# A change to a kernel

A Trainium2 kernel in raw Bass. Each change is traced through the code before it is run; then its result is given, and at the end why.

## The inputs

From the reference program:

~~~python
kernel_name = 'mk_decoder_postln_d1_seqx_r4_331bc4'
~~~

The reference program's inputs, by name, type and shape:

~~~text
x: float32 [16, 112, 1024]
ctx_4096: float32 [16, 375, 1024]
L0_attn_Wqkv: float32 [1024, 768]
L0_attn_bqkv: float32 [768]
L0_attn_Wo: float32 [256, 1024]
L0_attn_bo: float32 [1024]
L0_xattn_Wq: float32 [1024, 1024]
L0_xattn_bq: float32 [1024]
L0_xattn_Wk: float32 [1024, 1024]
L0_xattn_bk: float32 [1024]
L0_ffn_gate_qweight: int32 [128, 2752]
L0_ffn_gate_scales: float32 [8, 2752]
L0_ffn_gate_qzeros: int32 [8, 344]
L0_ffn_gate_g_idx: int32 [1024]
L0_ffn_up_qweight: int32 [128, 2752]
L0_ffn_up_scales: float32 [8, 2752]
L0_ffn_up_qzeros: int32 [8, 344]
L0_ffn_up_g_idx: int32 [1024]
L0_ffn_down_qweight: int32 [344, 1024]
L0_ffn_down_scales: float32 [21, 1024]
L0_ffn_down_qzeros: int32 [21, 128]
L0_ffn_down_g_idx: int32 [2752]
~~~

## The kernel

This version passes the check below. Parts that the changes do not touch are left out, as marked.

~~~python
from contextlib import ExitStack
import numpy as np
import concourse.bass as bass
from concourse import mybir
F32 = mybir.dt.float32
F16 = mybir.dt.float16
BF16 = mybir.dt.bfloat16
I32 = mybir.dt.int32
U32 = mybir.dt.uint32
ALU = mybir.AluOpType
ACT = mybir.ActivationFunctionType
AX = mybir.AxisListType
RMAX = bass.bass_isa.ReduceOp.max
P = 128
EPS = 1e-5
PASSES = ((0, 0), (0, 1), (1, 0))
def decoder_layer(nc, t_in, out):
    x_d, ctx_d = t_in["x"], t_in["ctx_4096"]
    NB, S, D = x_d.shape
    CTX = ctx_d.shape[1]
# ... lines 21 to 24 left out
    KC = D // P
    HC = HD // P
    GB = 4
    NG = NB // GB
    TG = GB * S
    NT = NB * S
# ... lines 31 to 34 left out
    HALF = 512
    CP = [min(P, CTX - c * P) for c in range(-(-CTX // P))]
    CC = len(CP)
# ... lines 38 to 42 left out
    x2_d = nc.dram_tensor("x2_scratch", (NT, D), F32).ap()
# ... lines 44 to 49 left out
    with ExitStack() as ctx:
        def sem(name):
            return ctx.enter_context(nc.semaphore(name))
        def sb(name, shape, dt):
            return ctx.enter_context(nc.sbuf_tensor(name, shape, dt))
        ARENA = 203 * 1024
        arena = sb("arena", [P, ARENA // 4], F32)
        def carve(byte, shape, dt):
            size = {F32: 4, I32: 4, U32: 4, F16: 2, BF16: 2}[dt]
            n = int(np.prod(shape)) * size
            assert byte % 4 == 0 and n % 4 == 0 and byte + n <= ARENA, (byte, n)
            v = arena[:, byte // 4:(byte + n) // 4]
            if dt is not F32:
                v = v.bitcast(dt)
            if len(shape) == 2:
                v = v.rearrange("p (a b) -> p a b", b=shape[1])
            elif len(shape) == 3:
                v = v.rearrange("p (a b c) -> p a b c", b=shape[1], c=shape[2])
            elif len(shape) == 4:
                v = v.rearrange("p (a b c d) -> p a b c d", b=shape[1], c=shape[2], d=shape[3])
            return v
# ... lines 71 to 75 left out
        at_yo = at_xt + KC * TG * 4
        at_gt = at_yo + 2 * D * 4
# ... lines 78 to 84 stand in the diff
        wq = [carve(at_x2t + KC * D * 4 + i * KC * P * 4, [KC, P], F32) for i in range(2)]
        sel = [carve(at_tab + m * 4 * P, [2, P], BF16) for m in range(2)]
# ... lines 87 to 91 left out
        x1p = carve(at_tab + 28 * P + 2 * D, [2, 2, D], F16)
        assert at_tab + 28 * P + 10 * D + 8 * S <= at_rest
        yo = carve(at_yo, [2, D], F32)
        xtp = carve(at_xt, [2, KC, TG], F16)
        gtp = carve(at_gt, [2, KC, TG], F16)
        acc_u = carve(at_ctxt, [D], F32)
        part = carve(at_ctxt + 4 * D, [D], F32)
# ... lines 99 to 102 left out
        otp = carve(at_gt + (2 * HC + 2) * TG * 4, [2, HC, TG], F16)
        m32 = carve(at_m - 8 * D, [KC, D], F32)
        mp = carve(at_m, [KC, 2, D], F16)
        wqkv = carve(at_m - 2 * 3 * HD * 4, [KC, 3 * HD], F32)
        wqp = carve(at_m, [KC, 2, 3 * HD], F16)
        wo = carve(at_xs, [HC, D], F32)
        wop = carve(at_m + KC * 3 * HD * 4, [HC, 2, D], F16)
        xs = carve(at_ctx, [GB, D], F32)
        v_sb = carve(at_ctx + GB * D * 4, [GB, HD], F32)
        bo_b = carve(at_ctx + (GB + 1) * D * 4, [D], F32)
        vb_b = carve(at_ctx + (GB + 2) * D * 4, [HD], F32)
# ... lines 114 to 121 stand in the diff
        idx_b = carve(at_tmp, [2, D], BF16)
        idx_w = carve(at_tmp + 4 * D, [FF], BF16)
        assert at_tmp + 4 * D + 2 * FF <= at_ctxt
# ... lines 125 to 145 left out
        wd = carve(at_rest, [NI, 2, D], F16)
        at_b = at_rest + NI * 2 * D * 2
        wgu = [[carve(at_b + ((1 - s) * 2 + m) * 4 * D, [2, KC, P], F16) for m in range(2)] for s in range(2)]
# ... lines 149 to 154 left out
        h_st = carve(at_b, [2, NT], F16)
# ... lines 156 to 160 left out
        ht = [carve(at_c + 8 * D + i * NI * 4 * P, [NI, 2, P], F16) for i in range(2)]
        assert NI * 4 * P <= 12 * D
        xf = [carve(at_x2t + i * D * 4, [D], F32) for i in range(2)]
# ... lines 164 to 170 stand in the diff
        def col(name, n=1):
            used[0] += n
# ... lines 173 to 186 left out
        cmx, cm1, pwc = col("cmx", CC + 1), col("cm1"), col("pwc")
        fc, il, ia = col("fc", GB), col("il", GB), col("ia", GB)
# ... lines 189 to 191 left out
        xmx, xmr, pwx, fx, abv, pwb, fo, ko, kq = [col(a) for a in ("xmx", "xmr", "pwx", "fx", "abv", "pwb", "fo", "ko", "kq")]
        assert used[0] <= 192, used[0]
# ... lines 194 to 204 stand in the diff
        s_w0 = sem("wqkv_low_chunks_in"); s_w1 = sem("wqkv_high_chunks_in"); s_wo = sem("wo_in")
        s_bias = sem("biases_in"); s_bo = sem("bo_in")
        s_xs = [sem(f"xs_in{b}") for b in range(GB)]
        s_xr = [sem(f"residual_in{i}") for i in range(2)]
        s_yout = [sem(f"rows_out{i}") for i in range(2)]
# ... lines 210 to 218 left out
        s_ch = sem("ctx_hi_ready"); s_cl = sem("ctx_lo_ready"); s_cm = sem("ctx_max_ready")
        s_cr = sem("ctx_max_rows_in_psum"); s_cs = sem("ctx_max_step"); s_cf = sem("ctx_factor_step"); s_ixo = sem("safe_indices_out")
# ... lines 221 to 227 stand in the diff
        s_mx = sem("max_ready"); s_nm = sem("neg_max_ready"); s_exp = sem("exp_done")
        s_rc = sem("recip_ready"); s_p = sem("probs_ready"); s_pt = sem("probsT_in_psum")
# ... lines 230 to 233 left out
        s_rstd = sem("rstd_ready"); s_n = sem("rows_normalised")
        s_wk = sem("wk_in"); s_wq = [sem(f"wq_in{i}") for i in range(2)]
        s_m = sem("m_in_psum"); s_me = sem("m_copied"); s_v2 = sem("v2_in_psum"); s_v2e = sem("v2_copied")
# ... lines 237 to 243 stand in the diff
        s_ex3 = sem("exp3_done"); s_rc3 = sem("recip3_ready")
        s_pt3 = sem("p3T_in_psum"); s_ph = sem("p3T_hi_ready"); s_pl = sem("p3T_lo_ready")
        s_at = sem("attended_in_psum")
        s_y3 = sem("sum3_ready"); s_hi = sem("x2_hi_ready"); s_lo = sem("x2_lo_ready")
# ... lines 248 to 260 left out
        def rows(ap, n):
            return ap[bass.ds(n * S, S), :]
        x_rows = x_d.rearrange("b s d -> (b s) d")
        NLN = 2 * NB
# ... lines 265 to 273 left out
        def known(n, limit):
            return isinstance(n, int) and n < limit
# ... lines 276 to 285 left out
        def _(dve):
            for i in range(2):
                dve.sem_inc(s_yout[i], 16)
                dve.sem_inc(s_x2t[i], 16)
                dve.sem_inc(s_x1o[i], 16)
                dve.sem_inc(s_ho[i], 32)
                dve.sem_inc(s_fin[i], 16)
            dve.sem_inc(s_hf, 2)
            dve.sem_inc(s_hl, 1)
            dve.sem_inc(s_hh, 1)
            def norm_stats(y, k, summed, first):
                n = y.shape[0]
                for h in range(2):
                    dve.wait_ge(summed, first + h)
                    dve.bn_stats(st[0:n, 6 * h:6 * h + 6], y[:, h * HALF:(h + 1) * HALF]).then_inc(s_st, 1)
                dve.wait_ge(s_st, 2 * k + 2)
                dve.sem_inc(s_seen, 1)
# ... lines 303 to 305 left out
            def x1_lo(n, b):
                dve.wait_ge(s_x1h, n + 1)
                dve.scalar_tensor_tensor(x1p[0:S, b % 2, 1, :], yo[0:S, b % 2, :], XS, x1p[0:S, b % 2, 0, :],
                                         ALU.mult, ALU.subtract).then_inc(s_x1l, 1)
            def norm_apply(y, k, done):
                n = y.shape[0]
                dve.wait_ge(s_rstd, k + 1)
                dve.tensor_scalar(y, y, mv[0:n, 0:1], rstd[0:n, :], ALU.subtract, ALU.mult).then_inc(done, 1)
            def x_lo(g, places):
                for k in places:
                    c = KC - 1 - k
                    dve.wait_ge(s_xh, KC * g + k + 1)
                    dve.scalar_tensor_tensor(xtp[:, 1, c, :], bk[xt_bank[k % 4]][:, 0:TG], fx, xtp[:, 0, c, :],
                                             ALU.mult, ALU.subtract).then_inc(s_xl, 1)
# ... lines 320 to 346 left out
            def self_attention(g, more, beside=()):
# ... lines 348 to 377 left out
                for c in range(HC):
                    dve.wait_ge(s_oh, HC * g + c + 1)
                    dve.scalar_tensor_tensor(otp[:, 1, c, :], bk[3 - c][:, 0:TG], fo, otp[:, 0, c, :], ALU.mult,
                                             ALU.subtract).then_inc(s_ol, 1)
# ... lines 382 to 387 left out
                for b in range(GB):
                    n = g * GB + b
                    dve.wait_ge(s_xb, n + 1)
                    dve.wait_ge(s_yout[b % 2], 16 * (2 * g + b // 2 + 1))
# ... lines 392 to 407 left out
            def table_rows():
# ... lines 409 to 419 left out
                dve.wait_ge(s_const, 4)
# ... lines 421 to 492 left out
            def wo_split():
# ... lines 494 to 500 left out
                for c in range(HC):
                    dve.wait_ge(s_woh, c + 1)
                    dve.scalar_tensor_tensor(wop[:, c, 1, :], wo[:, c, :], fww[:, 1:2], wop[:, c, 0, :], ALU.mult,
                                             ALU.subtract).then_inc(s_wol, 1)
# ... lines 505 to 517 left out
            for k in range(KC):
                c = KC - 1 - k
                dve.wait_ge(s_wph, k + 1)
                dve.scalar_tensor_tensor(wqp[:, c, 1, :], wqkv[:, c, :], fww[:, 0:1], wqp[:, c, 0, :], ALU.mult,
                                         ALU.subtract).then_inc(s_wpl, 1)
# ... lines 523 to 534 left out
            def row_term(n, b):
                dve.wait_ge(s_xr3[b % 2], slot_fills(n, b))
                dve.wait_ge(s_yout[b % 2], 16 * NB // 2 + slot_fills(n, b))
                if not known(n, 2):
                    dve.wait_ge(s_lo, n - 1)
                dve.tensor_tensor_reduce(yo[0:S, b % 2, :], xr3[0:S, b % 2, :], u_b[0:S, :], 1.0, 0.0,
                                         ALU.mult, ALU.add, rr[0:S, b:b + 1]).then_inc(s_re, 1)
            def softmax_in(n, b):
# ... lines 543 to 545 left out
                dve.wait_ge(s_l, n + 1)
                dve.wait_ge(s_rb, n + 1)
                dve.tensor_scalar(sp_[0:S, 0:CTX], bk[5][0:S, 0:CTX], il[0:S, b:b + 1], rr[0:S, b:b + 1],
# ... lines 549 to 558 stand in the diff
                                        apply_absolute_value=True)
                if c == CC - 1:
# ... lines 561 to 563 left out
            def context_largest(n):
                dve.wait_ge(s_cr, n + 1)
                dve.tensor_reduce(pwc, rows_of_max[0 if known(n, 2) else 1], AX.X, ALU.max).then_inc(s_cf, 1)
            def context_factor(n, b, undo=True):
                k = [1]
                def step(ins):
                    ins.then_inc(s_cf, 1)
                    k[0] += 1
                    dve.wait_ge(s_cf, 4 * n + k[0])
                dve.wait_ge(s_cf, 4 * n + 1)
# ... lines 574 to 576 left out
                dve.tensor_scalar(ia[:, b:b + 1], pwc, 2.0 ** -14 / XS, None, ALU.mult)
                step(dve.reciprocal(fc[:, b:b + 1], pwc))
# ... lines 579 to 586 stand in the diff
                    ins = dve.scalar_tensor_tensor(pt3[0:CP[c], 1, c, :], bk[4][0:CP[c], c * P:c * P + S], XS,
                                                   pt3[0:CP[c], 0, c, :], ALU.mult, ALU.subtract)
                ins.then_inc(s_pl, 1)
            def x2_lo(n, b):
                dve.wait_ge(s_hi, n + 1)
                dve.scalar_tensor_tensor(x2p[0:S, b % 2, 1, :].rearrange("p (c q) -> p c q", c=KC),
                                         yo[0:S, b % 2, :].rearrange("p (q c) -> p c q", c=KC), XS,
                                         x2p[0:S, b % 2, 0, :].rearrange("p (c q) -> p c q", c=KC),
                                         ALU.mult, ALU.subtract).then_inc(s_lo, 1)
            def add_attended(n, b):
                y = yo[0:S, b % 2, :]
# ... lines 598 to 603 left out
                for h in range(2):
                    cols = slice(h * HALF, (h + 1) * HALF)
                    dve.wait_ge(s_at, 2 * n + h + 1)
                    dve.scalar_tensor_tensor(y[:, cols], bk[6 + h][0:S, :], rc3[0:S, b:b + 1],
                                             xr3[0:S, b % 2, cols], ALU.mult, ALU.add).then_inc(s_y3, 1)
            def normalise(n, b, beside=None):
                y = yo[0:S, b % 2, :]
                norm_stats(y, NB + n, s_y3, 2 * n + 1)
                if beside is not None:
                    context_max(beside, 0)
                norm_apply(y, NB + n, s_n)
            def cross_attention(g, more):
                for b, n, has in batches(g, more):
                    softmax_in(n, b)
                    if not known(n, 1):
# ... lines 619 to 626 stand in the diff
                    if has(2):
                        context_max(n + 2, 2)
                    if not known(n, 1):
                        x2_lo(n - 1, b + 1)
                    add_attended(n, b)
                    if has(2):
                        context_largest(n + 2)
                        context_factor(n + 2, (b + 2) % GB)
                    if has(2):
                        context_lo(n + 2, (b + 2) % GB, 0)
                    if has(1):
                        row_term(n + 1, (b + 1) % GB)
                    if has(2):
                        context_lo(n + 2, (b + 2) % GB, 1)
                    if has(2):
# ... lines 642 to 647 left out
            def largest_of_m(lo, hi, to):
                dve.wait_ge(s_me, 2 + hi)
# ... lines 650 to 655 stand in the diff
                context_max(0, c)
            context_largest(0)
            context_factor(0, 0, False)
            largest_of_m(0, 5, 0)
            for c in range(CC):
                context_lo(0, 0, c)
            for c in range(CC):
# ... lines 663 to 667 left out
            dve.wait_ge(s_v2e, 1)
# ... lines 669 to 680 left out
            dve.tensor_scalar(il[:, 0:1], ia[:, 0:1], ig, XS * 2.0 ** 14, ALU.mult, ALU.mult)
            for c in reversed(range(KC)):
# ... lines 683 to 689 stand in the diff
            for c in range(CC):
                context_lo(1, 1, c)
# ... lines 692 to 697 left out
            def dequant(q, kind, s, e):
# ... lines 699 to 719 left out
                dve.tensor_tensor(w, w.bitcast(U32), zeros, ALU.subtract).then_inc(s_dq, 1)
                dve.wait_ge(s_dq, 2 * q + 2)
                dve.tensor_tensor(w, w, scales, ALU.mult).then_inc(s_wf, 1)
            def hidden(i, t):
# ... lines 724 to 739 left out
                dve.tensor_tensor(h_st[0:n, 1, cols], h_f[0:n, :], h_st[0:n, 0, cols], ALU.subtract).then_inc(s_hl, 1)
# ... lines 741 to 762 left out
            with dve.Fori(0, TT // 2) as e:
                for s in range(2):
# ... lines 765 to 767 left out
                    for c in range(2):
                        cols = slice(c * HALF, (c + 1) * HALF)
# ... lines 770 to 775 left out
        def _(pool):
            pool.memset(ident[:], 1.0).then_inc(s_cc, 1)
            pool.memset(mhalf, -0.5).then_inc(s_const, 1)
            pool.iota(rowid.bitcast(I32), pattern=[[0, 1]], base=0, channel_multiplier=1).then_inc(s_const, 1)
            pool.memset(ones[:], 1.0).then_inc(s_const, 1)
# ... lines 781 to 788 stand in the diff
            def x_largest(g):
                pool.wait_ge(s_xm, g + 1)
                pool.sem_inc(s_seen2, 1)
# ... lines 792 to 795 left out
            def self_attention(g, more, largest=True):
                if more and largest:
                    x_largest(g + 1)
                for b in range(GB):
                    if b + 1 < GB:
                        add_bo(g, b + 1)
                    elif more:
# ... lines 803 to 826 left out
            def m_chunk(e, i):
# ... lines 828 to 841 left out
                pool.sem_inc(s_seen2, 1)
# ... lines 843 to 845 left out
            def g_lo(k, y, q):
                t = slice(q * 2 * S, (q + 1) * 2 * S)
                pool.wait_ge(s_ge, k + 1)
                pool.tensor_tensor(gtp[:, 1, y, t], g_f, gtp[:, 0, y, t], ALU.subtract).then_inc(s_gl, 1)
# ... lines 850 to 864 left out
            def low_part(q, dst, kind):
# ... lines 866 to 869 left out
                pool.tensor_tensor(dst[1], src, dst[0], ALU.subtract).then_inc(s_wl, 1)
# ... lines 871 to 886 left out
        def _(act):
            act.sem_inc(s_me, 2)
            def x_hi(g, places):
                for k in places:
                    act.wait_ge(s_xt, KC * g + k + 1)
                    act.activation(xtp[:, 0, KC - 1 - k, :], bk[xt_bank[k % 4]][:, 0:TG], ACT.Identity, scale=fx).then_inc(s_xh, 1)
            def x1_hi(n, b, filled):
                act.wait_ge(s_n, n + 1)
                act.wait_ge(s_x1o[b % 2], 16 * filled)
                act.activation(x1p[0:S, b % 2, 0, :], yo[0:S, b % 2, :], ACT.Identity, scale=XS).then_inc(s_x1h, 1)
            def self_attention(g, more):
# ... lines 898 to 904 left out
                if known(g, 1):
                    act.wait_ge(s_wf1, T["fwo"])
                    for c in range(HC):
                        act.activation(wop[:, c, 0, :], wo[:, c, :], ACT.Identity, scale=fww[:, 1:2]).then_inc(s_woh, 1)
# ... lines 909 to 915 left out
                for c in range(HC):
                    act.wait_ge(s_o, HC * g + c + 1)
                    act.activation(otp[:, 0, c, :], bk[3 - c][:, 0:TG], ACT.Identity, scale=fo).then_inc(s_oh, 1)
# ... lines 919 to 925 left out
            for k in range(KC):
# ... lines 927 to 929 left out
                act.activation(wqp[:, c, 0, :], wqkv[:, c, :], ACT.Identity, scale=fww[:, 0:1]).then_inc(s_wph, 1)
# ... lines 931 to 936 left out
            def m_chunk(e, i, more):
# ... lines 938 to 941 left out
                act.activation(m32[:, bass.ds(2 * e + i, 1), :].rearrange("p a b -> p (a b)"),
                               psum[:, i * 1024:(i + 1) * 1024], ACT.Identity).then_inc(s_me, 1)
            def g_out(k, y, q):
                act.wait_ge(s_g, k + 1)
                act.activation(gtp[:, 0, y, q * 2 * S:(q + 1) * 2 * S], bk[2 + y % 2][:, 0:2 * S], ACT.Identity,
                               scale=kg, bias=v2s[:, y:y + 1])
                if not known(k, 1):
# ... lines 949 to 962 stand in the diff
                act.wait_ge(s_x2t[b % 2], 16 * filled)
                act.activation(x2p[0:S, b % 2, 0, :].rearrange("p (c q) -> p c q", c=KC),
                               yo[0:S, b % 2, :].rearrange("p (q c) -> p c q", c=KC), ACT.Identity,
                               scale=XS).then_inc(s_hi, 1)
            def probs_hi(n):
                act.wait_ge(s_pt3, n + 1)
                for c in range(CC):
                    ins = act.activation(pt3[0:CP[c], 0, c, :], bk[4][0:CP[c], c * P:c * P + S], ACT.Identity, scale=XS)
# ... lines 971 to 990 stand in the diff
                        act.wait_ge(s_at, 2 * n + 2)
# ... lines 992 to 994 left out
                    if has(2):
                        context_hi(n + 2, (b + 2) % GB, 2)
            x1_hi(NB - 1, GB - 1, NB // 2)
# ... lines 998 to 1001 left out
            for c in range(CC):
                context_hi(0, 0, c)
            m_chunk(KC // 2 - 1, 1, False)
# ... lines 1005 to 1018 stand in the diff
            for y in range(KC):
# ... lines 1020 to 1022 left out
                if y < CC:
# ... lines 1024 to 1028 left out
            def high_part(q, dst, kind):
                act.wait_ge(s_wf, q + 1)
                if kind == 2:
                    for i in range(2):
                        act.wait_ge(s_x2t[i], 16 * (NB // 2 + 1))
# ... lines 1034 to 1036 left out
                act.activation(dst, src, ACT.Identity).then_inc(s_wh, 1)
            def hidden(i, t):
# ... lines 1039 to 1043 left out
                if joint:
                    act.activation(up_c[0:n, :], bk[t % 2][P - n:P, 0:TG], ACT.Identity).then_inc(s_uo, 1)
# ... lines 1046 to 1048 left out
                act.activation(h_st[0:n, 0, t * TG:(t + 1) * TG], h_f[0:n, :], ACT.Identity).then_inc(s_hh, 1)
# ... lines 1050 to 1071 left out
        def _(pe):
            def transposed_rows(g, places):
                for k in places:
# ... lines 1075 to 1079 left out
                    for b in range(GB):
                        mm = pe.transpose(bk[xt_bank[k % 4]][:, b * S:(b + 1) * S], xs[0:S, b, KC - 1 - k::KC],
                                          ident[0:S, 0:S])
                    mm.then_inc(s_xt, 1)
            def product(out, pairs, last=None):
                for k, (a, r) in enumerate(pairs):
                    mm = pe.matmul(out, a, r, start=(k == 0), stop=(k == len(pairs) - 1))
                return mm
            pe.wait_ge(s_const, 4)
            def self_attention(g, more):
                pe.wait_ge(s_xl, KC * (g + 1))
                if known(g, 1):
                    for c in reversed(range(KC)):
                        pe.wait_ge(s_wpl, KC - c)
                        for f in range(2):
                            for w, a in PASSES:
                                mm = pe.matmul(bk[2 + f][:, 0:TG], wqp[:, c, w, f * P:(f + 1) * P], xtp[:, a, c, :],
                                               start=(c == KC - 1 and (w, a) == PASSES[0]),
                                               stop=(c == 0 and (w, a) == PASSES[-1]))
                            if c == 0:
                                mm.then_inc(s_qk, 1)
# ... lines 1101 to 1113 left out
                for b in range(GB):
                    t = slice(b * S, (b + 1) * S)
                    mm = product(bk[2][0:S, t], [(qkt[:, c, t], qkt[:, HC + c, t]) for c in range(HC)])
                mm.then_inc(s_s, 1)
                for b in range(1, GB):
                    mm = v_rows(b)
                    if b % 2:
                        mm.then_inc(s_v, 1)
                pe.wait_ge(s_p, g + 1)
                pe.wait_ge(s_ve, 2 * g + 1)
                for b in range(GB):
                    mm = pe.transpose(bk[4][0:S, b * S:(b + 1) * S], pr[0:S, b, :], ident[0:S, 0:S])
                mm.then_inc(s_pt, 1)
# ... lines 1127 to 1130 left out
                for c in range(HC):
                    for b in range(GB):
                        mm = product(bk[3 - c][:, b * S:(b + 1) * S],
                                     [(v_sb[0:S, b, c * P:(c + 1) * P], pt[0:S, b, :])])
                    mm.then_inc(s_o, 1)
# ... lines 1136 to 1155 left out
            def m_chunk(e, i):
                pe.wait_ge(s_wq[i], 16 * (e + 1))
                pe.wait_ge(s_me, 2 * e + i + 1)
                for h in range(2):
                    mm = product(bk[2 * i + h], [(wq[i][:, c, :], wk[:, c, h * HALF:(h + 1) * HALF])
                                                 for c in range(KC)])
                mm.then_inc(s_m, 1)
            def largest_of_context(n):
                pe.wait_ge(s_cm, n + 1)
                pe.matmul(rows_of_max[0 if known(n, 2) else 1], cm1[:, 0:1].to_broadcast([P, P]), ident[:],
# ... lines 1166 to 1172 left out
            pe.wait_ge(s_cf, 1)
# ... lines 1174 to 1180 left out
            for h in range(2):
                mm = pe.matmul(psum[0:S, 2048 + h * HALF:2048 + (h + 1) * HALF], ones[:].to_broadcast([P, S]),
                               acc_u[:, h * HALF:(h + 1) * HALF], start=True, stop=True)
            mm.then_inc(s_ub, 1)
            def g_chunk(y, q):
# ... lines 1186 to 1217 stand in the diff
                for r in range(CC):
                    mm = pe.transpose(bk[4][0:CP[r], r * P:r * P + S], sp_[0:S, r * P:r * P + CP[r]],
                                      ident[0:S, 0:S])
# ... lines 1221 to 1233 stand in the diff
                    if has(2):
                        pe.wait_ge(s_ge, KC + 4 * n - 1)
# ... lines 1236 to 1254 stand in the diff
                        largest_of_context(n + 2)
# ... lines 1256 to 1263 stand in the diff
                for y in range(2):
                    for w, a in PASSES:
                        mm = pe.matmul(bk[2 + y][:, 0:2 * S], mp[:, c, w, y * P:(y + 1) * P], xtp[:, a, c, 0:2 * S],
                                       start=(c == KC - 1 and (w, a) == PASSES[0]),
                                       stop=(c == 0 and (w, a) == PASSES[-1]))
                    if c == 0:
                        mm.then_inc(s_g, 1)
# ... lines 1271 to 1281 left out
            def gather_strips(q, pieces):
                free_banks(q)
                for j in range(8):
# ... lines 1285 to 1287 left out
                    for m, table, lo, hi in pieces:
# ... lines 1289 to 1292 left out
                        mm = pe.matmul(to, sel[m][rows_, k, :], of, start=True, stop=True)
                mm.then_inc(s_ga, 1)
# ... lines 1295 to 1300 left out
            def gather_down(q, i):
                pe.wait_ge(s_sc, 16 * (i + 1))
                free_banks(q)
                for h in range(2):
                    for k, base in enumerate((2048, 3072)):
                        rows_ = slice(64 * k, 64 * k + 64)
                        mm = pe.matmul(psum[:, base + h * HALF:base + (h + 1) * HALF], selc[rows_, :],
                                       tab_d[rows_, h * HALF:(h + 1) * HALF], start=True, stop=True)
                mm.then_inc(s_ga, 1)
            def chunk(i, s, e, more):
                pe.wait_ge(s_wl, 3 * i + 1)
                last, joint = known(i, NI) and i == NI - 2, is_last(i)
                for t in range(4):
                    cols = slice(t * TG, (t + 1) * TG)
                    if t == 3:
                        for k in range(2):
                            pe.wait_ge(s_x2t[k], 16 * (NB // 2 + 1))
# ... lines 1318 to 1332 left out
            pe.wait_ge(s_y3, 2 * NB)
# ... lines 1334 to 1337 left out
            for i in range(2):
                pe.wait_ge(s_x2t[i], 16 * (NB // 2 - 1))
# ... lines 1340 to 1364 left out
        def _(sp):
            wqkv_v = t_in["L0_attn_Wqkv"].rearrange("(p c) f -> p c f", c=KC)
            for b in range(GB):
                sp.dma_start(xs[0:S, b, :], rows(x_rows, b)).then_inc(s_xs[b], 16)
# ... lines 1369 to 1374 left out
            for m, name in enumerate(("gate", "up", "down")):
# ... lines 1376 to 1378 left out
                index = t_in[f"L0_ffn_{name}_g_idx"]
                if m < 2:
                    sp.dma_start(qz[0][64 * m:64 * m + 64, :], zeros.rearrange("(p c) -> p c", p=64)).then_inc(s_tin[0], 16)
                    sp.dma_start(x_int[0][:, m * KC:(m + 1) * KC], index.rearrange("(p c) -> p c", p=P)).then_inc(s_tin[0], 16)
                else:
                    sp.dma_start(qz[1], zeros.rearrange("(p c) -> p c", p=P)).then_inc(s_tin[0], 16)
                    sp.dma_start(x_int[1][0:64, :], index.rearrange("(p c) -> p c", p=64)).then_inc(s_tin[0], 16)
            sp.dma_start(wo, t_in["L0_attn_Wo"].rearrange("(c p) n -> p c n", p=P)).then_inc(s_wo, 16)
            sp.dma_start(bo_b, t_in["L0_attn_bo"].partition_broadcast(P)).then_inc(s_bo, 16)
            for n in range(2):
                sp.dma_start(xr[0:S, n, :], rows(x_rows, n)).then_inc(s_xr[n], 16)
# ... lines 1390 to 1395 left out
            def load_group(g):
                sp.wait_ge(s_xt, KC * g)
                for b in range(GB):
                    sp.dma_start(xs[0:S, b, :], rows(x_rows, g * GB + b)).then_inc(s_xs[b], 16)
            def store_parts(n, s):
                sp.wait_ge(s_x1l, n + 1)
                sp.dma_start(rows(x1p_d, n), x1p[0:S, s, :, :].rearrange("p l d -> p (l d)")).then_inc(s_x1o[s], 16)
            def load_x1t(m, b):
                sp.dma_start_transpose(xtp.rearrange("p l k t -> p (l k) t")[:, :, b * S:(b + 1) * S],
                                       rows(x1p_d, m)).then_inc(s_x1t[b // 2], 16)
            def self_attention(g, rows_next, more):
                if rows_next:
                    load_group(g + 2)
                for b in range(GB):
                    if more or b + 2 < GB:
                        sp.wait_ge(s_y, 2 * (g * GB + b + 1))
                        sp.dma_start(xr[0:S, b % 2, :], rows(x_rows, g * GB + b + 2)).then_inc(s_xr[b % 2], 16)
                    sp.wait_ge(s_n, g * GB + b + 1)
                    sp.dma_start(rows(x1_d, g * GB + b), yo[0:S, b % 2, :]).then_inc(s_yout[b % 2], 16)
# ... lines 1415 to 1450 left out
            for i in range(2):
                sp.wait_ge(s_yout[i], 16 * (NB // 2 + 1))
            def load_residual(n, b):
                sp.dma_start(xr3[0:S, b % 2, :], rows(x1_d, n)).then_inc(s_xr3[b % 2], 16)
            ctx_rows = ctx_d.rearrange("b s d -> (b s) d")
            def load_ctx(n, c):
                base = n * CTX + c * P
                if c < CC - 1:
                    sp.dma_start(cx[:, c, :], ctx_rows[bass.ds(base, P), :]).then_inc(s_cx[c], 16)
                    return
                even = CP[c] // 16 * 16
                sp.dma_start(cx[0:even, c, :], ctx_rows[bass.ds(base, even), :]).then_inc(s_cx[c], 16)
                sp.dma_start(cx[even:CP[c], c, :], ctx_rows[bass.ds(base + even, CP[c] - even), :]).then_inc(s_cx[c], 16)
            def next_ctx(n):
                for c in range(CC):
                    if not (isinstance(n, int) and n == 0):
                        sp.wait_ge(s_cl, CC * (n - 1) + c + 1)
                    load_ctx(n, c)
            next_ctx(0)
            store_parts(NB - 1, (NB - 1) % 2)
# ... lines 1471 to 1475 left out
            for i in range(2):
# ... lines 1477 to 1484 stand in the diff
                                       x2p[0:S, s, :, :].rearrange("p l d -> p (l d)")).then_inc(s_x2t[s], 16)
            def cross_attention(g, loop):
                for b in range(GB):
                    n = g * GB + b
                    if loop and b % 2 == 0:
# ... lines 1490 to 1508 stand in the diff
                    sp.dma_start(to, t_in[f"L0_ffn_{name}_qweight"][:, bass.ds(i * P, w)].bitcast(
                        U32)).then_inc(s_qw[s], 16)
                for r in range(4):
                    for lo, hi in ((0, 3 * GU), (3 * GU, 4 * GU)):
                        at = 0 if lo == 0 else P
                        sp.dma_start(tabc[s][32 * r + lo:32 * r + hi, :, at:at + w],
                                     tabr_d[:, lo:hi, bass.ds(i * P, w)].rearrange("m g c -> g m c")).then_inc(s_tc[s], 16)
# ... lines 1516 to 1529 left out
            def chunk(i, s, w_down, w_next):
# ... lines 1531 to 1535 left out
                if w_next:
                    load_chunk(i + 2, s, w_next)
                if isinstance(i, int) and i == NI - 1:
                    load_first_tile()
                for u in range(2):
# ... lines 1541 to 1545 left out
                                     h_st[:, l, u * NT // 2:(u + 1) * NT // 2].rearrange("p (t c) -> p t c", c=P)
                                     ).then_inc(s_ho[u], 16)
# ... lines 1548 to 1555 stand in the diff
                    chunk(2 * e + s, s, P, P)
            chunk(NI - 4, 0, P, P)
# ... lines 1558 to 1569 left out
            def load_x2(tile, s):
                sp.dma_start(xf[s], x2_d[bass.ds(tile * P, P), :]).then_inc(s_xf[s], 16)
# ... lines 1572 to 1593 left out
def kernel(**inputs):
# ... lines 1595 to 1600 left out
    for name in _INS:
        a = _np.ascontiguousarray(inputs[name])
        arrays[f"in_{name}"] = a
        t_in[name] = nc.dram_tensor(f"in_{name}", a.shape, _mybir.dt.from_np(a.dtype), kind="ExternalInput").ap()
# ... lines 1605 to 1608 left out
~~~

## The check

Each version is built for the chip and then run in the instruction-level simulator with its race detector on. The run must end, and the outputs must be finite and agree with the reference within bounds. A version can fail by a data race, a semaphore race, a deadlock, NaN or inf, wrong values, a read of memory that it has not written, or a refusal by the build. The simulator fills memory that was never written with NaN and refuses most reads of bytes that still belong to an earlier tile.

## Change 1, to the kernel above

~~~diff
--- before.py
+++ after.py
@@ -78,7 +78,8 @@
         at_m = at_gt + KC * TG * 4
         at_ctx = at_m + KC * D * 4
         at_ctxt = at_ctx + 3 * CC * D * 4
-        at_pt3 = at_ctxt + KC * CTX * 4
+        CTXP = CC * P
+        at_pt3 = at_ctxt + KC * CTXP * 4
         at_ub = at_pt3 + CC * S * 4
         x2t = carve(at_x2t, [2, KC, NT], F16)
         wk = carve(at_x2t, [KC, D], F32)
@@ -114,8 +115,8 @@
         xr = carve(at_ctxt, [2, D], F32)
         x2p = carve(at_xs, [2, 2, D], F16)
         cx = carve(at_ctx, [CC, D], F32)
-        cxp = [carve(at_ctx + (1 + i) * CC * D * 4, [2, CC, D], F16) for i in range(2)]
-        cxt = carve(at_ctxt, [2, KC, CTX], F16)
+        cxp = [carve(at_ctx + (1 + i) * CC * D * 4, [CC, 2, D], F16) for i in range(2)]
+        cxt = carve(at_ctxt, [2, KC, CTXP], F16)
         pt3 = carve(at_pt3, [2, CC, S], F16)
         u_b = carve(at_ub, [D], F32)
         at_tmp = at_ctx + (GB + 2) * D * 4 + HD * 4
@@ -164,7 +165,6 @@
         yf = [carve(at_x2t + (2 + i) * D * 4, [D], F32) for i in range(2)]
         ident = sb("ident", [P, P], F32)
         ones = sb("ones", [P, 1], F32)
-        ident_h = sb("ident_f16", [P, P], F16)
         sp_ = sb("logits", [P, CTX + 1], F32)
         small = sb("small", [P, 192], F32)
         used = [0]
@@ -194,11 +194,7 @@
         psum = ctx.enter_context(nc.psum_tensor("psum", [P, 8 * 512], F32))
         bk = [psum[:, i * 512:(i + 1) * 512] for i in range(8)]
         rows_of_max = (bk[7][:, 0:P], bk[2][:, 0:P])
-        bkh = [b.bitcast(F16).rearrange("p (l c) -> p l c", l=2) for b in bk]
         xt_bank = (0, 1, 6, 7)
-        ct_bank = (0, 1, 6, 7)
-        CT_ACT, CT_DVE = (0, 1, 2, 3, 4, 6), (5, 7)
-        NA, ND = len(CT_ACT), len(CT_DVE)
         LOW = 1e-25
         LOW1 = 1e-18
         s_const = sem("constants"); s_cc = sem("constant_step")
@@ -221,7 +217,7 @@
         s_sc = sem("down_selection_in"); s_selo = sem("down_selection_out")
         s_ub = sem("u_rows_in_psum"); s_pv = sem("bqbk_parts"); s_pu = sem("bqWk_parts"); s_uc = sem("Wqbk_parts")
         s_mm = sem("m_max_step"); s_mf = sem("m_max_all"); s_fs = sem("m_factor_step"); s_mh = sem("m_hi_ready")
-        s_ml = sem("m_lo_ready"); s_gl = sem("g_lo_ready"); s_ih = sem("f16_identity"); s_seen2 = sem("wait_seen")
+        s_ml = sem("m_lo_ready"); s_gl = sem("g_lo_ready"); s_seen2 = sem("wait_seen")
         s_ube = sem("u_rows_copied")
         s_qk = sem("qk_in_psum"); s_qke = sem("qk_copied")
         s_s = sem("scores_in_psum"); s_v = sem("v_in_psum"); s_ve = sem("v_copied")
@@ -237,7 +233,7 @@
         s_tin = [sem(f"table_input{i}_in") for i in range(3)]; s_t = sem("table_step"); s_amx = sem("scale_max_all")
         s_tabo = sem("tables_out")
         s_cx = [sem(f"ctx_chunk{c}_in") for c in range(CC)]
-        s_ct = sem("ctxT_in_psum"); s_cta = sem("ctxT_even_copied"); s_ctd = sem("ctxT_odd_copied")
+        s_ct = sem("ctxT_in")
         s_g = sem("g_in_psum"); s_ge = sem("g_copied"); s_re = sem("row_term_ready")
         s_l = sem("logits_in_psum"); s_le = sem("logits_copied"); s_rb = sem("row_term_with_biases")
         s_lm = sem("logit_max")
@@ -549,10 +545,6 @@
                                   ALU.mult, ALU.add).then_inc(s_le, 1)
                 dve.wait_ge(s_le, n + 1)
                 dve.tensor_reduce(nm3[0:S, :], sp_[0:S, 0:CTX], AX.X, ALU.max, negate=True).then_inc(s_lm, 1)
-            def context_t(n):
-                for c in CT_DVE:
-                    dve.wait_ge(s_ct, KC * n + c + 1)
-                    dve.tensor_copy(cxt[:, :, c, :], bkh[ct_bank[c % 4]][:, :, 0:CTX]).then_inc(s_ctd, 1)
             def context_max(n, c):
                 dve.wait_ge(s_cx[c], chunk_in(n, c))
                 ins = dve.tensor_reduce(cmx[0:CP[c], c:c + 1], cx[0:CP[c], c, :], AX.X, ALU.max,
@@ -579,8 +571,8 @@
                 step(dve.tensor_scalar(fc[:, b:b + 1], fc[:, b:b + 1], 2.0 ** 14, None, ALU.mult))
             def context_lo(n, b, c):
                 dve.wait_ge(s_ch, CC * n + c + 1)
-                dve.scalar_tensor_tensor(cxp[b % 2][0:CP[c], 1, c, :], cx[0:CP[c], c, :], fc[0:CP[c], b:b + 1],
-                                         cxp[b % 2][0:CP[c], 0, c, :], ALU.mult, ALU.subtract).then_inc(s_cl, 1)
+                dve.scalar_tensor_tensor(cxp[b % 2][0:CP[c], c, 1, :], cx[0:CP[c], c, :], fc[0:CP[c], b:b + 1],
+                                         cxp[b % 2][0:CP[c], c, 0, :], ALU.mult, ALU.subtract).then_inc(s_cl, 1)
             def probs_lo(n):
                 dve.wait_ge(s_ph, n + 1)
                 for c in range(CC):
@@ -619,8 +611,6 @@
                         normalise(n - 1, (b + 1) % 2, n + 2 if has(2) else None)
                     else:
                         context_max(n + 2, 0)
-                    if has(1):
-                        context_t(n + 1)
                     if has(2):
                         context_max(n + 2, 1)
                     probs_lo(n)
@@ -650,6 +640,8 @@
                 factor_step(dve.tensor_reduce(mgp[:, to:to + 1], m32[:, lo:hi, :].rearrange("p a b -> p (a b)"), AX.X,
                                               ALU.max, apply_absolute_value=True))
             x1_lo(NB - 1, GB - 1)
+            for i in range(2):
+                dve.memset(cxp[i][96:P, CC - 1, :, :], 0.0)
             factor_step(dve.memset(cmx, 0.0))
             factor_step(dve.memset(cmx[:, CC:], LOW))
             for c in range(CC):
@@ -683,7 +675,6 @@
                 dve.wait_ge(s_mh, KC - c)
                 dve.scalar_tensor_tensor(mp[:, c, 1, :], m32[:, c, :], fm, mp[:, c, 0, :], ALU.mult,
                                          ALU.subtract).then_inc(s_ml, 1)
-            context_t(0)
             dve.wait_ge(s_ub, 1)
             dve.tensor_copy(u_b[0:S, :], psum[0:S, 2048:3072]).then_inc(s_ube, 1)
             context_factor(1, 1)
@@ -781,8 +772,6 @@
             pool.wait_ge(s_cc, 1)
             pool.affine_select(out=ident[:], in_=ident[:], compare_op=ALU.is_equal, fill=0.0, base=0,
                                pattern=[[-1, P]], channel_multiplier=1).then_inc(s_const, 1)
-            pool.wait_ge(s_const, 4)
-            pool.tensor_copy(ident_h[:], ident[:]).then_inc(s_ih, 1)
             def inverse_std(k, n):
                 pool.wait_ge(s_eps, k + 1)
                 pool.tensor_tensor(rstd[0:n, :], ve[0:n, :], mhalf[0:n, :], ALU.pow).then_inc(s_rstd, 1)
@@ -949,14 +938,10 @@
                     act.wait_ge(s_gl, k)
                 act.activation(g_f, bk[2 + y % 2][:, 0:2 * S], ACT.Identity, scale=kg,
                                bias=v2s[:, y:y + 1]).then_inc(s_ge, 1)
-            def context_t(n, chunks):
-                for c in chunks:
-                    act.wait_ge(s_ct, KC * n + c + 1)
-                    act.activation(cxt[:, :, c, :], bkh[ct_bank[c % 4]][:, :, 0:CTX], ACT.Identity).then_inc(s_cta, 1)
             def context_hi(n, b, c):
                 if c == 0:
                     act.wait_ge(s_cf, 4 * n + 4)
-                act.activation(cxp[b % 2][0:CP[c], 0, c, :], cx[0:CP[c], c, :], ACT.Identity,
+                act.activation(cxp[b % 2][0:CP[c], c, 0, :], cx[0:CP[c], c, :], ACT.Identity,
                                scale=fc[0:CP[c], b:b + 1]).then_inc(s_ch, 1)
             def x2_hi(n, b, filled):
                 act.wait_ge(s_n, NB + n + 1)
@@ -971,20 +956,14 @@
                 ins.then_inc(s_ph, 1)
             def cross_attention(g, more):
                 for b, n, has in batches(g, more):
-                    if has(1):
-                        context_t(n + 1, CT_ACT[:4])
                     act.wait_ge(s_lm, n + 1)
                     act.activation(sp_[0:S, 0:CTX], sp_[0:S, 0:CTX], ACT.Exp, bias=nm3[0:S, :],
                                    accum_out=rs3[0:S, b:b + 1]).then_inc(s_ex3, 1)
                     if has(2):
                         g_out(KC + 4 * n, 4 * (b % 2), 1 - b // 2)
-                    if has(1):
-                        context_t(n + 1, CT_ACT[4:5])
                     probs_hi(n)
                     if not known(n, 1):
                         x2_hi(n - 1, b + 1, 2 * g + (b + 1) // 2)
-                    if has(1):
-                        context_t(n + 1, CT_ACT[5:])
                     if has(2):
                         g_out(KC + 4 * n + 1, 4 * (b % 2) + 1, 1 - b // 2)
                         g_out(KC + 4 * n + 2, 4 * (b % 2) + 2, 1 - b // 2)
@@ -1005,14 +984,12 @@
             act.wait_ge(s_v2, 1)
             act.activation(v2, bk[6][:, 0:KC], ACT.Identity)
             act.activation(c0[0:S, :], bk[6][0:S, KC:KC + 1], ACT.Identity).then_inc(s_v2e, 1)
-            context_t(0, CT_ACT[:4])
             act.wait_ge(s_fs, T["fm"])
             act.wait_ge(s_me, KC + 2)
             for c in reversed(range(KC)):
                 if c < KC - 2:
                     act.wait_ge(s_ml, KC - 2 - c)
                 act.activation(mp[:, c, 0, :], m32[:, c, :], ACT.Identity, scale=fm).then_inc(s_mh, 1)
-            context_t(0, CT_ACT[4:])
             act.wait_ge(s_fs, T["g"])
             act.wait_ge(s_tabo, 16 * 12)
             act.wait_ge(s_selo, 16)
@@ -1186,32 +1163,11 @@
                 product(bk[2 + y % 2][:, 0:2 * S],
                         [(mp[:, c, w, y * P:(y + 1) * P], xtp[:, a, c, q * 2 * S:(q + 1) * 2 * S])
                          for c in range(KC) for w, a in PASSES]).then_inc(s_g, 1)
-            def context_t(n, b, chunks=range(KC)):
-                if chunks[0] == 0:
-                    pe.wait_ge(s_cl, CC * (n + 1))
-                for c in chunks:
-                    if c == 2 and known(n, 1):
-                        pe.wait_ge(s_v2e, 1)
-                        pe.wait_ge(s_cf, 4 + 1)
-                    elif c == 2 and not known(n, 2):
-                        pe.wait_ge(s_y3, 2 * (n - 1))
-                    if c in (4, 5, 6, 7):
-                        if c - 4 in CT_ACT:
-                            pe.wait_ge(s_cta, NA * n + CT_ACT.index(c - 4) + 1)
-                        else:
-                            pe.wait_ge(s_ctd, ND * n + CT_DVE.index(c - 4) + 1)
-                    for l in range(2):
-                        for r in range(CC):
-                            mm = pe.transpose(bkh[ct_bank[c % 4]][:, l, r * P:r * P + CP[r]],
-                                              cxp[b % 2][0:CP[r], l, r, c * P:(c + 1) * P], ident_h[0:CP[r], 0:CP[r]])
-                    mm.then_inc(s_ct, 1)
-            def context_t_out(n):
-                pe.wait_ge(s_cta, NA * (n + 1))
-                pe.wait_ge(s_ctd, ND * (n + 1))
             def logits(n, b):
+                pe.wait_ge(s_ct, 16 * CC * (n + 1))
                 if b % 2 == 0:
                     pe.wait_ge(s_gl, KC + 4 * n)
-                product(bk[5][0:S, 0:CTX], [(gtp[:, w, c, b * S:(b + 1) * S], cxt[:, a, c, :])
+                product(bk[5][0:S, 0:CTX], [(gtp[:, w, c, b * S:(b + 1) * S], cxt[:, a, c, 0:CTX])
                                             for c in range(KC) for w, a in PASSES]).then_inc(s_l, 1)
             def probs_t(n):
                 pe.wait_ge(s_ex3, n + 1)
@@ -1221,13 +1177,16 @@
                 mm.then_inc(s_pt3, 1)
             def attended(n, b):
                 pe.wait_ge(s_pl, n + 1)
+                if known(n, 1):
+                    pe.wait_ge(s_v2e, 1)
+                    pe.wait_ge(s_cf, 4 + 1)
+                else:
+                    pe.wait_ge(s_y3, 2 * n)
                 for h in range(2):
-                    product(bk[6 + h][0:S, :], [(pt3[0:CP[r], w, r, :], cxp[b % 2][0:CP[r], a, r, h * HALF:(h + 1) * HALF])
+                    product(bk[6 + h][0:S, :], [(pt3[0:CP[r], w, r, :], cxp[b % 2][0:CP[r], r, a, h * HALF:(h + 1) * HALF])
                                                 for r in range(CC) for w, a in PASSES]).then_inc(s_at, 1)
             def cross_attention(g, more):
                 for b, n, has in batches(g, more):
-                    if known(n, 1):
-                        context_t_out(0)
                     logits(n, b)
                     if has(2) and b % 2 == 0:
                         pe.wait_ge(s_x1t[1 - b // 2], 32 * (g + 1 + b // 2))
@@ -1236,19 +1195,13 @@
                         if not known(n, 1):
                             pe.wait_ge(s_cf, 4 * (n + 1) + 1)
                         g_chunk(4 * (b % 2), 1 - b // 2)
-                    if has(1):
-                        context_t(n + 1, (b + 1) % GB, range(KC // 2))
                     if has(2):
                         pe.wait_ge(s_ge, KC + 4 * n)
                         g_chunk(4 * (b % 2) + 1, 1 - b // 2)
-                    if has(1):
-                        context_t(n + 1, (b + 1) % GB, range(KC // 2, KC))
                     probs_t(n)
                     if has(2):
                         pe.wait_ge(s_ge, KC + 4 * n + 1)
                         g_chunk(4 * (b % 2) + 2, 1 - b // 2)
-                    if has(1):
-                        context_t_out(n + 1)
                     attended(n, b)
                     if has(2):
                         pe.wait_ge(s_ge, KC + 4 * n + 3)
@@ -1256,8 +1209,6 @@
                     if has(2):
                         g_chunk(4 * (b % 2) + 3, 1 - b // 2)
             pe.wait_ge(s_me, KC + 2)
-            pe.wait_ge(s_ih, 1)
-            context_t(0, 0)
             pe.wait_ge(s_x1t[0], 32)
             for c in reversed(range(KC)):
                 pe.wait_ge(s_ml, KC - c)
@@ -1477,8 +1428,19 @@
                 sp.wait_ge(s_x1o[i], 16 * (NB // 2 + 1))
             for n in range(2):
                 load_residual(n, n)
+            def load_cxt(n, s):
+                sp.wait_ge(s_cl, CC * (n + 1))
+                if not known(n, 1):
+                    sp.wait_ge(s_l, n)
+                for r in range(CC):
+                    sp.dma_start_transpose(cxt.rearrange("p l k t -> p (l k) t")[:, :, r * P:(r + 1) * P],
+                                           cxp[s][:, r, :, :].rearrange("p l d -> p (l d)")).then_inc(s_ct, 16)
             next_ctx(1)
+            load_cxt(0, 0)
             next_ctx(2)
+            def store_x2(n, s):
+                sp.wait_ge(s_n, NB + n + 1)
+                sp.dma_start(rows(x2_d, n), yo[0:S, s, :]).then_inc(s_yout[s], 16)
             def load_x2t(n, s):
                 sp.wait_ge(s_lo, n + 1)
                 sp.dma_start_transpose(x2t.rearrange("p l k t -> p (l k) t")[:, :, bass.ds(n * S, S)],
@@ -1490,19 +1452,20 @@
                         sp.wait_ge(s_g, KC + 4 * n)
                         for k in range(2):
                             load_x1t(n + GB + k, b + k)
+                    if loop or n + 1 < NB:
+                        load_cxt(n + 1, (b + 1) % 2)
+                    else:
+                        sp.wait_ge(s_l, NB)
+                        load_chunk(0, 0, P)
+                        load_chunk(1, 1, P)
                     if not known(n, 1):
+                        store_x2(n - 1, (b + 1) % 2)
                         load_x2t(n - 1, (b + 1) % 2)
                     if loop or n + 2 < NB:
                         sp.wait_ge(s_y3, 2 * (n + 1))
                         load_residual(n + 2, (b + 2) % GB)
                     if loop or n + 3 < NB:
                         next_ctx(n + 3)
-                    if known(n, NB) and n == NB - 1:
-                        sp.wait_ge(s_l, NB)
-                        load_chunk(0, 0, P)
-                        load_chunk(1, 1, P)
-                    sp.wait_ge(s_n, NB + n + 1)
-                    sp.dma_start(rows(x2_d, n), yo[0:S, b % 2, :]).then_inc(s_yout[b % 2], 16)
             def load_chunk(i, s, w):
                 for m, name in enumerate(("gate", "up")):
                     to = qw[s][m][:, 0:w] if w == P else qw[s][0][:, m * w:(m + 1) * w]
@@ -1548,8 +1511,9 @@
                     if u == 0 and isinstance(i, int) and i == NI - 1:
                         sp.wait_ge(s_ho[0], 32 * (NI + 1))
                         sp.dma_start(ht[0][:, NI - 1], h_d[0, :, NI - 1]).then_inc(s_h0, 16)
+            store_x2(NB - 1, (NB - 1) % 2)
+            load_x2t(NB - 1, (NB - 1) % 2)
             sp.wait_ge(s_yout[(NB - 1) % 2], 16 * (NB + 1))
-            load_x2t(NB - 1, (NB - 1) % 2)
             sp.wait_ge(s_selo, 16)
             with sp.Fori(0, NI // 2 - 2) as e:
                 for s in range(2):
~~~

### Trace

1. The hunks in order.
   - Offsets: `CTXP = CC * P`; `at_pt3` and `at_ub` move up by KC·(CTXP−CTX)·4 bytes.
   - `cxp` becomes `[CC, 2, D]` and `cxt` becomes `[2, KC, CTXP]`.
   - `ident_h`, `bkh`, `ct_bank`, `CT_ACT`, `CT_DVE`, `NA`, `ND`, `s_ih`, `s_cta` and `s_ctd` go. `s_ct` now counts DMA completions.
   - DVE: `context_t` goes, `context_lo` is reindexed, and two memsets of `cxp[i][96:P, CC - 1]` appear.
   - Pool: the f16 identity copy goes.
   - ACT: `context_t` goes and `context_hi` is reindexed.
   - PE: `context_t` and `context_t_out` go. `logits` waits `s_ct`, and `attended` gains waits on `s_v2e`, `s_cf` and `s_y3`.
   - SP: `load_cxt` and `store_x2` appear. The order inside `cross_attention` changes, and the last x2 store moves to the tail.

2. Sizes. Two halves of 512 give D = 1024 and KC = 8. Chunk indices 0, 1 and 2 are named in the cross loop, so CC = 3. Then CTXP = 384 and `cxt` is 2·8·384·2 = 12288 bytes. The growth is 32·(384−CTX) bytes, under 4 KiB. `at_x2t` and other parts of the layout are left out, so no total can be formed. `ident_h` gives back 256 bytes.

3. Does the transpose put the right features in the right place? The source `cxp[s][:, r, :, :].rearrange("p l d -> p (l d)")` is [128, 2048], contiguous because the layout is now `[CC, 2, D]`. Column block j = l·8+k holds features k·128+p. The destination `(l k) t` at `r*P:(r+1)*P` gives `cxt[p, l, k, r*128+t]`. The removed PE code put `cxp[.., l, r, c*P + p]` at `cxt[p, l, c, r*P + t]`, the same mapping. The l and k dims merge, since the l stride is KC·384. `logits` reads `0:CTX` only. Values match.

4. Is the transpose legal? The Trainium skill's DMA page asks for HWDGE, an SBUF destination, 2-byte data, a partition dim that is a multiple of 16, and 32-byte alignment. SP issues it, the dtype is F16 and there are 128 source partitions. Row pitch is 768 bytes, r steps 256 bytes, and source blocks are 4096 bytes apart. `load_x2t` already has an SBUF source. The same page warns of two transposing streams; `load_x1t`, `load_x2t` and `load_cxt` all issue from SP, so there is one stream.

5. Who writes the padded rows? `context_hi` and `context_lo` fill `0:CP[c]`. The memset fills 96:128 of chunk 2 in both buffers. If CP[2] exceeds 96 every source row is written. The start partition 96 is a quadrant start. `context_hi` later writes rows 96:CP[2] on ACT. It waits `s_cf >= 4`, raised by DVE instructions issued after the memsets on its strict FIFO, and the reciprocal chain waits each step. `context_lo` is on DVE itself. Chunk 2's tail is not rewritten afterwards, so zeros persist.

6. What else lies under those memset bytes? `cxp[0]` chunk 2 is at_ctx+20K to 24K, exactly `bo_b`. The readers of `bo_b` precede the last x1 rows, and `x1_lo(NB - 1, ...)` before the memset depends on those. `cxp[1]` chunk 2 is at_ctx+32K to 36K, possibly the end of `idx_w`, which belongs to the table phase. Its last reader is left out, so this stays unread.

7. `s_ct` values. `load_cxt(n)` raises 3·16 = 48. `logits(n)` waits 48(n+1): 48, 96, ..., 48·NB. Could a partial increment of n+1 satisfy the wait for n? `load_cxt(n+1)` waits `s_l >= n+1`, which `logits(n)` raises only after seeing 48(n+1). The two batches are never in flight together, and that wait also protects the single `cxt` buffer. Every wait is at the full total.

8. `cxp` reuse. `context_hi(n + 2)` overwrites `cxp[n % 2]`. It waits `s_cf` 4(n+2)+4, which DVE raises after `add_attended(n)`. That follows `attended(n)`, hence `logits(n)`, hence all 48 completions for n. The DMA reads are over. Conversely, `load_cxt` waits `s_cl` 3(n+1), and each `context_lo` first waits `s_ch`, so hi and lo are both in place.

9. PSUM. Banks 6 and 7 were guarded through `context_t`. Now `attended(0)` waits `s_v2e` (ACT read bk[6]) and `s_cf >= 5` (`context_largest(1)` read bk[7]). `attended(n)` waits `s_y3 >= 2n`, so `add_attended(n-1)` has read both. Banks 0 and 1 are no longer used here. `rows_of_max` for n ≥ 2 is bk[2], whose wait `s_cf 4*(n+1)+1` stays. `s_ih` and `s_cta` leave no printed waiter behind.

10. Deadlock, first trips. SP preamble: `next_ctx(1)` needs `s_cl` 1..3, `load_cxt(0)` needs 3, and `next_ctx(2)` needs 4..6. DVE reaches `context_lo(1, 1)` without any wait on `s_ct`. For n = 0, `load_cxt(1)` needs `s_cl` 6 and `s_l` 1; both come. For n = 5, it needs `s_cl` 21 (DVE trip 4) and `s_l` 6. Then `store_x2(4)` needs `normalise(4)`, which DVE does in trip 5 after `softmax_in(5)`. `row_term(6)` waits for that store, already issued. `load_residual(7)` needs `s_y3` 12, from `add_attended(5)`, which follows `attended(5)`, and that asks `s_y3` 10. No cycle.

11. Last trip, n = NB−1. The else branch waits `s_l` NB and loads two FFN chunks, now before `load_x2t(NB-2)`. The wait on `s_l` is the one the passing code put there. At the tail, `store_x2(NB - 1)` precedes the wait 16(NB+1): 16 primed + 8·NB + 8·NB·1 for the slot in each phase, which sums to 16(NB+1). Balanced.

12. First write of `cxt`. `acc_u` and `part` share `at_ctxt`. PE reads `acc_u` for `s_ub`. Formerly the ACT/DVE writes of `cxt` followed PE's `context_t(0, 0)`, which is later in PE order. Now `load_cxt(0, 0)` waits only `s_cl >= 3`, and the printed chain is `s_cr`, `s_cf` 1..4, `s_ch`, `s_cl`. PE's `s_ub` matmul sits after `pe.wait_ge(s_cf, 1)` and is in no link of that chain. Is there another order? The SP lines just before (1415 to 1450, 1471 to 1475), the PE lines 1174 to 1180 and the DVE lines around the factor step are left out; any could hold a wait. The printed lines do not close this, nor do they prove it open.

13. Step 11's arithmetic, restated: 16 + 16·NB/2 + 16·NB/2 = 16(NB+1). It stands.

14. Weighing. Mapping, counts, buffer reuse, PSUM guards and progress all close. The rewrite moves every guard that went with the removed blocks. The riskiest new access is `load_cxt(0, 0)` over `acc_u`, whose order with the `s_ub` matmul rests on lines not shown; a data race there is the main way to fail. The table-phase bytes under the `cxp[1]` memset and the arena limit come next. The steady-state access is closed by `sp.wait_ge(s_l, n)` and `pe.wait_ge(s_ct, 16 * CC * (n + 1))`. A pass is forecast, with moderate confidence.

Verdict before the run: it passes the check (chance of passing: 62 in 100).

### Result

The version failed with a data race.

~~~text
RaceCondition: Single-core race (core 0)
WRITE(arena) without proper synchronization with prior op READ(arena) which is Pool instruction #110, but this WRITE is only synchronized with Pool instructions through #93. The current op is SDMA packets on HWDGE queue of SP (qSPDynamicHW) engines 0,1,2,3,4,5,6,7,8,9,10,11,12,13,14,15 (#125 on engine 0).
Prior Instruction I-2446 :  PL TensorTensor wait:S[bqWk_parts]>=R[Pool_tmp_2443] out=[dt.float32@arena_set+50896:[[51968, 128], [1, 1024]]] in=[dt.float32@arena_set+50896:[[51968, 128], [1, 1024]], dt.float32@arena_set+48512:[[51968, 128], [1, 1024]]] op=AluOpType.add  update:S[bqWk_parts]++1
Current Instruction I-8393 :  SP DmaTransposeAnt wait:S[ctx_lo_ready]>=3 out=[dt.float16@arena_set+94976:[[103936, 128], [384, 16], [1, 128]]] in=[dt.float16@arena_set+82688:[[103936, 128], [1, 2048]]] tile_src_rows=16 tile_src_cols=128  update:S[ctxT_in]+=16
~~~

## Trying a fix

Step 12 found it: SP's DmaTransposeAnt waits only `ctx_lo_ready>=3` and writes arena +94976 (f16), f32 47488 to 50560. Pool #110 (I-2446) reads `part` there at 48512; SP is ordered only through #93. `load_cxt(0, 0)` needs the deleted block's ordering behind `s_ub` and `s_v2e`.

~~~diff
--- before.py
+++ after.py
@@ -1437,4 +1437,6 @@
                                            cxp[s][:, r, :, :].rearrange("p l d -> p (l d)")).then_inc(s_ct, 16)
             next_ctx(1)
+            sp.wait_ge(s_ub, 1)
+            sp.wait_ge(s_v2e, 1)
             load_cxt(0, 0)
             next_ctx(2)
~~~

`s_ub` follows the matmuls that read the finished `acc_u`, so it likely follows Pool's last addition too; `s_v2e` restores the order that ACT's removed first copy had. DVE passes both waits before `context_lo(1, 1)`, so neither should need SP's later `next_ctx(2)`. Counts and space do not change. The left-out PE lines and faults hidden later, such as the earlier `load_chunk` calls, remain the risk. Chance of passing: 77 in 100.

The patched version passed the check.

The run confirms that the two waits before `load_cxt(0, 0)` remove the race and cause no deadlock; the version was not run on a chip. That `s_ub` follows Pool's last addition is a guess at left-out lines: the printed addition writes at f32 50896, outside `acc_u`, so the `acc_u` matmul alone does not show it. The range 47488 to 50560 in the try is all of `cxt`; the printed transpose writes one chunk of it, in strips of 64 words that end below 50432. The fault named no PSUM bytes, so `s_v2e`, which marks ACT's reads of `bk[6]`, may be more order than needed. The run does not show which of the two orders the DMA behind Pool.

## Why change 1 failed

The rule is that a DMA's write must be ordered behind the earlier reads and writes of its bytes, which here takes a wait on SP; it comes from the race message, and the Trainium skill's overview calls unsynchronised access to the same memory a real hazard.

Before the change, PE issued the `s_ub` matmuls ahead of `context_t(0, 0)`, and ACT and DVE wrote `cxt` only after `s_ct`. A chip could corrupt the u sums, depending on timing.

The trace in hindsight. Step 12 reached the place and found `s_ub` in no link of the chain. It then treated the old guard as possibly replaced by lines not shown, and considered only PE's read of `acc_u`. It named `part` but not its readers. The diff showed the guard leaving: the removed `context_t(0, 0)` stood behind the `s_ub` matmul on PE, while SP gained only `sp.wait_ge(s_cl, CC * (n + 1))` for n = 0.

Step 14, "The rewrite moves every guard that went with the removed blocks", is false, and so is its claim that buffer reuse closes; step 12 had left both open.

Step 5 leaned on DVE FIFO order for the memsets; the Trainium skill says a Vector op's DRAIN is not a visibility fence. No run objected, which settles nothing for the chip. Step 4 quoted the 32-byte rule without checking the base: 94976·2 = 189952 = 32·5936, so the offset within the arena keeps it; the arena's own start address is not printed. The possible overlap in step 6 stands unchanged in the patched version, which the check accepted.

To carry over. When a buffer's producer moves from compute engines to a DMA queue, list every earlier user of the aliased bytes and find what orders the new queue behind each, directly or through a chain of waits. The first fill needs this most, because its old order may have come only from the removed instructions' place on another engine.
